# A change to a kernel

A Trainium2 kernel in raw Bass. Each change is traced through the code before it is run; then its result is given, and at the end why.

## The inputs

The reference program's inputs, by name, type and shape:

~~~text
x: float32 [32, 64, 256]
ctx_2048: float32 [32, 64, 256]
L0_xattn_Wh: float32 [2, 128, 128]
L0_xattn_wg_w: float32 [256, 256]
L0_xattn_wo_w: float32 [256, 256]
L0_xattn_gn_gamma: float32 [256]
L0_xattn_gn_beta: float32 [256]
L0_ffn_gate_w: float32 [16, 256]
L0_ffn_w_gate: float32 [16, 176, 256]
L0_ffn_w_up: float32 [16, 176, 256]
L0_ffn_w_down: float32 [16, 256, 176]
L1_ffn_gate_w: float32 [16, 256]
L1_ffn_expert_up_w: float32 [16, 352, 256]
L1_ffn_expert_down_w: float32 [16, 256, 176]
L1_ffn_shared_up_w: float32 [704, 256]
L1_ffn_shared_down_w: float32 [256, 352]
~~~

## The kernel

This version passes the check below. Parts that the changes do not touch are left out, as marked.

~~~python
from contextlib import ExitStack
import numpy as np
import concourse.bass as bass
from concourse import mybir
F32 = mybir.dt.float32
F32R = mybir.dt.float32r
BF16 = mybir.dt.bfloat16
I32 = mybir.dt.int32
U32 = mybir.dt.uint32
ALU = mybir.AluOpType
ACT = mybir.ActivationFunctionType
AX = mybir.AxisListType.X
P = 128
B, S, D = 32, 64, 256
TOK = B * S
NT = TOK // P
DK = D // P
BLK = 512
NBLK = TOK // BLK
TPB = BLK // P
E = 16
HID = 176
SHARED = 352
EXPERT_SLABS = E * HID // P
# ... lines 25 to 33 left out
HPH = HEADS // DK
VW = 2 * (HD + 1)
WCOLS = 3 * DK * P
# ... lines 37 to 39 left out
PREP_FROM = 7
ROUTE_FROM = 7
HALF_HID = HID // 2
WEXP = DK * 2 * HID + 2 * D
REGION = TOK + P
DUMMY = E * REGION
ROW = D + 2 * E
NOWHERE = TOK
TILES = ((TOK - BLK) * TOPK[0] + E * (P - 1)) // P, (TOK * TOPK[1] + E * (P - 1)) // P
FIRST = 0, TILES[0]
XG, YS, META = 4, 4, 16
# ... lines 51 to 53 left out
def retention_mixture_layers(nc, x_d, ctxT_d, keys_d, vals_d, wh_d, wg_d, wo_d, gamma_d, beta_d, router_d,
# ... lines 55 to 59 left out
    with ExitStack() as ctx:
        def sb(name, shape, dt=F32):
            return ctx.enter_context(nc.sbuf_tensor(name, shape, dt))
        def sem(name):
            return ctx.enter_context(nc.semaphore(name))
# ... lines 65 to 70 left out
        offset = sb("offset", [P, 3, NT])
# ... lines 72 to 74 left out
        x_hi_at = nc.sbuf_base
        x_hi = sb("x_hi", [P, 2, DK, BLK], F32R)
        x_lo = sb("x_lo", [P, 2, DK, BLK], F32R)
        arena_at = nc.sbuf_base
        late = E * WEXP + 2 * WCOLS
        arena = sb("arena", [P, late + NT * ROW])
        big = arena[:, 0:4 * TOK]
        experts = arena[:, 0:E * WEXP]
        xT = big[:, 0:DK * TOK].rearrange("p (k n) -> p k n", k=DK)
        qT = big[:, DK * TOK:2 * DK * TOK].rearrange("p (k n) -> p k n", k=DK)
        ctxT = arena[:, 2 * DK * TOK:3 * DK * TOK].rearrange("p (k n) -> p k n", k=DK)
        val_buf = arena[:, 3 * DK * TOK:late]
        row_buf = arena[:, late:late + NT * ROW].rearrange("p (t n) -> p t n", t=NT)
        key_width = 2 * DK * HPH * S
        vals = arena[:, 2 * key_width:2 * key_width + B * PAIRS * VW].rearrange("p (b i w) -> p b i w", b=B, i=PAIRS)
        ring_at = 2 * key_width + B * PAIRS * VW
        sums = arena[:, ring_at:ring_at + RING * (SUMS - 1) * D].rearrange("p (u n d) -> p u n d", u=RING, n=SUMS - 1)
        last_sums = arena[:, 0:2 * NT * D].rearrange("p (n t d) -> p n t d", n=2, t=NT)
        w2 = nc.alloc_sbuf_tensor_at("w2", [P, 2, WCOLS], F32R, offset=arena_at + 4 * E * WEXP)
        kT = val_buf[:, 0:DK * TOK].rearrange("p (k n) -> p k n", k=DK)
        work = sb("work", [P, 8 * BLK])
        def pair_of(at, width):
            return work[:, at:at + 2 * width].rearrange("p (s n) -> p s n", s=2)
# ... lines 98 to 104 left out
        counts, tiles_of, tiles_upto, before, held = (table(E) for _ in range(5))
# ... lines 106 to 151 left out
        weights_at = nc.sbuf_base
        weights = sb("weights", [P, 2, E // HALF, BLK])
        x_third = nc.alloc_sbuf_tensor_at("x_third", [P, 2, DK, BLK], F32R, offset=weights_at)
# ... lines 155 to 161 left out
        place_idx = sb("place_idx", [P, NT, 8], U32)
        meta = sb("meta", [P, META, 2])
        zeros = sb("zeros", [P, P], BF16)
# ... lines 165 to 170 stand in the diff
        h_lo = sb("h_lo", [P, 2, BLK], F32R)
        raw = w_raw[:].rearrange("p s n -> p (s n)")
        xg = raw[:, 0:XG * D].rearrange("p (s n) -> p s n", s=XG)
# ... lines 174 to 179 stand in the diff
        bank = [psum[:, i, :] for i in range(8)]
        prep_bank = bank[5]
        def xn_of(ln, t):
            if ln == 3 or ln == 1 and t >= TPB:
                return row_buf[:, t, 0:D]
# ... lines 185 to 195 stand in the diff
            slot = j % 3
            if slot == 2:
                return x_third[:, 0], x_third[:, 1]
            return x_hi[:, slot], x_lo[:, slot]
# ... lines 200 to 208 left out
            return prep_bank[:, 0:D]
        def logits_at(ln, j):
            at = prep_bank if ln == 1 else bank[1] if j < NBLK - 1 else bank[4]
# ... lines 212 to 218 stand in the diff
            sem(n) for n in ("ident_in", "consts_in", "wh_in", "attw_in"))
        vals_in = [sem(f"vals_in{b}") for b in range(2)]
# ... lines 221 to 227 stand in the diff
            proj_done, x_added = (sem(n) for n in (
                "v_done", "v_evac", "g_done", "g_relu", "gates_ready", "o_done", "gn_var", "gn_ready", "wy_ready",
                "wyT_done", "wyT_evac", "proj_done", "x_added"))
        router_split, logits_done, z_ready, ez_ready, cwp_ready, cwT_done, cwT_evac, weights_done, weights_ready = (
            sem(n) for n in ("router_split", "logits_done", "z_ready", "ez_ready", "cwp_ready", "cwT_done", "cwT_evac",
                             "weights_done", "weights_ready"))
        w_in = [sem(f"w_in{j}") for j in range(RAW)]
        up_hi, down_hi, up_split, down_split, gate_done, up_done, down_done = (
            sem(n) for n in ("up_hi", "down_hi", "up_split", "down_split", "gate_done", "up_done", "down_done"))
        first_up_split, first_down_split = sem("first_up_split"), sem("first_down_split")
        silu_ready, sgc_ready, h_ready, h_hi_ready, h_lo_ready, y_added, yn_ready = (
            sem(n) for n in ("silu_ready", "sgc_ready", "h_ready", "h_hi_ready", "h_lo_ready", "y_added", "yn_ready"))
        keys_in = [sem(f"keys_in{j}") for j in range(3)]
        s_done, s_evac, smax_ready, shifted, probs_ready, pT_done, \
            pT_evac, pv_done, att_added = (sem(n) for n in (
                "s_done", "s_evac", "smax_ready", "shifted",
                "probs_ready", "pT_done", "pT_evac", "pv_done", "att_added"))
        dve_chain, pool_chain, out_done = sem("dve_chain"), sem("pool_chain"), sem("out_done")
        slab_in, slab_hi, slab_split, pad_in, pads_out, experts_in = (
            sem(n) for n in ("slab_in", "slab_hi", "slab_split", "pad_in", "pads_out", "experts_in"))
        mask_ready, place_done, idx_ready, counts_done, lines_ready, lines_done, ids_ready = (
            sem(n) for n in ("mask_ready", "place_done", "idx_ready", "counts_done", "lines_ready", "lines_done",
                             "ids_ready"))
        att_norm, pads_ready, last_done, last_evac = (
            sem(n) for n in ("att_norm", "pads_ready", "last_done", "last_evac"))
        rows_out = [sem(f"rows_out{j}") for j in range(NBLK)]
        sums_set, summed = sem("sums_set"), sem("summed")
        sums_in = [sem(f"sums_in{u}") for u in range(RING // 2)]
        xg_in = [sem(f"xg_in{j}") for j in range(XG)]
        ys_out = [sem(f"ys_out{j}") for j in range(YS)]
        last_clear = sem("last_clear")
        last_in = [sem(f"last_in{b}") for b in range(NBLK)]
        xt_done, xt_evac, eup_done, esilu_ready, eh_ready, eht_done, eht_evac, ey_done, ey_evac, combined = (
            sem(n) for n in ("xt_done", "xt_evac", "eup_done", "esilu_ready", "eh_ready", "eht_done", "eht_evac",
                             "ey_done", "ey_evac", "combined"))
        STEPS = EXPERT_SLABS
        SHARED_STEPS = [(k // SHARED_SLABS, k % SHARED_SLABS, STEPS + k) for k in range(NBLK * SHARED_SLABS)]
        ALL_STEPS = STEPS + NBLK * SHARED_SLABS
# ... lines 266 to 277 stand in the diff
        block = ctx.enter_context(nc.Block())
        @block.sync
        def _(sp):
            sp.dma_start(ident[:], identf_d).then_inc(ident_in, 16)
            for j in range(NBLK):
# ... lines 283 to 286 left out
                cols = slice(BLK * j, BLK * (j + 1))
                sp.dma_start(ctxT[:, :, cols], ctxT_d[:, :, cols]).then_inc(ctx_in[j], 16)
# ... lines 289 to 300 left out
            def zero_rows(sum_d, first, tiles, done):
                src = pad_d[:, 0:D].unsqueeze(1).broadcast_to([P, tiles, D])
                dst = sum_d[first:first + P * tiles, :].rearrange("(t p) d -> p t d", p=P)
# ... lines 304 to 314 left out
            sp.wait_ge(tr_done[0], NT)
# ... lines 316 to 323 left out
            for m in range(RAW, STEPS):
# ... lines 325 to 327 left out
            def send_pads(layer):
                sp.wait_ge(pads_ready, layer + 1)
                for e in range(E):
                    at = sp.value_load(ids[0:1, 3 * P + e:3 * P + e + 1], min_val=0, max_val=E * REGION - P)
                    sp.dma_start(region_d[layer][bass.ds(at, P), :], pad).then_inc(pads_out, 16)
            def load_rows(layer, i):
                if i >= XG:
                    sp.wait_ge(xt_done, i - XG + 1)
# ... lines 336 to 338 left out
                at = sp.value_load(ids[0:1, P + c:P + c + 1], min_val=0, max_val=DUMMY)
                col = sp.value_load(ids[0:1, 2 * P + c:2 * P + c + 1], min_val=D, max_val=ROW - 2)
                sp.dma_start(xg[:, i % XG, :], region_d[layer][bass.ds(at, P), 0:D]).then_inc(xg_in[i % XG], 16)
                sp.dma_start(meta[:, i % META, :], region_d[layer][bass.ds(at, P), bass.ds(col, 2)]) \
                    .then_inc(xg_in[i % XG], 16)
            def all_scattered(upto):
# ... lines 345 to 362 stand in the diff
            def load_sums(t):
                u, row = (t - TPB) % RING, slice(P * (t - TPB), P * (t - TPB + 1))
                at_least(sp, summed, t - TPB - RING // 2 + 1)
                sp.dma_start(x[:, t, :], sums_d[0][row, :]).then_inc(sums_in[u % (RING // 2)], 16)
# ... lines 367 to 387 stand in the diff
            send_pads(1)
            for j in range(NBLK):
                sp.wait_ge(rows_out[j], rows_sent(1, j))
# ... lines 391 to 393 left out
            for i in range(FIRST[1], sum(TILES)):
                load_rows(1, i)
            all_scattered(sum(TILES))
            sp.wait_ge(ey_done, sum(TILES))
# ... lines 398 to 408 left out
        def _(pool):
# ... lines 410 to 414 left out
            def norm_scale(ln, j):
                t = slice(TPB * j, TPB * (j + 1))
# ... lines 417 to 421 left out
                else:
                    below = offset[:, ln - 1, t]
# ... lines 424 to 437 left out
            def first_up(m):
                up = slice(0, 2 * DK * P)
                pool.wait_ge(up_hi, m + 1)
                pool.tensor_tensor(w_lo[:, m, up], w_raw[:, m, up], w_hi[:, m, up], ALU.subtract) \
                    .then_inc(first_up_split, 1)
            for t in range(NT):
                p = t % 2
                if t >= PREP_FROM and (t - PREP_FROM) % TPB == 0:
                    norm_scale(1, (t - PREP_FROM) // TPB)
# ... lines 447 to 457 left out
            def first_down(m):
                down = slice(2 * DK * P, WCOLS)
                pool.wait_ge(down_hi, m + 1)
                pool.tensor_tensor(w_lo[:, m, down], w_raw[:, m, down], w_hi[:, m, down], ALU.subtract) \
                    .then_inc(first_down_split, 1)
            def send_rows(ln, j, first, last):
                layer = ln // 2
                pool.wait_ge(idx_ready, nth(ln, j))
                for t in range(TPB * j + first, TPB * j + last):
# ... lines 467 to 477 left out
            for i in range(FIRST[0], FIRST[1]):
# ... lines 479 to 481 left out
                pool.wait_ge(xg_in[i % XG], 32 * (i // XG + 1))
# ... lines 483 to 487 left out
            def split_slab(m):
                hi, lo = slab_halves(m)
                pool.wait_ge(slab_hi, m + 1)
                pool.tensor_tensor(lo, w_raw[:, m, :], hi.bitcast(F32), ALU.subtract).then_inc(slab_split, 1)
# ... lines 492 to 494 left out
            for t in range(NT):
# ... lines 496 to 502 left out
                pool.tensor_tensor(sc, sc, mx, ALU.subtract).then_inc(shifted, 1)
# ... lines 504 to 516 left out
            for i in range(FIRST[1], sum(TILES)):
                pool.wait_ge(ey_evac, i + 1)
                pool.wait_ge(xg_in[i % XG], 32 * (i // XG + 1))
# ... lines 520 to 524 left out
        def _(act):
            def high(ln, t):
                act.wait_ge(tr_done[ln], t + 1)
                cols = slice(P * (t % TPB), P * (t % TPB + 1))
                act.copy(halves(ln, t // TPB)[0][:, :, cols],
                         tr_bank(ln, t).rearrange("p (k n) -> p k n", k=DK)).then_inc(tr_hi, 1)
# ... lines 531 to 534 left out
            def up_high(m):
                q, r, up = m % 2, m % RAW, slice(0, 2 * DK * P)
                act.wait_ge(w_in[r], 16 * (m // RAW) + 16)
                at_least(act, up_done, m - 1)
                act.copy(w_hi[:, q, up], w_raw[:, r, up]).then_inc(up_hi, 1)
# ... lines 540 to 553 stand in the diff
                         tr_bank(0, t).rearrange("p (k n) -> p k n", k=DK)).then_inc(tr_evac[0], 1)
                if t % TPB == TPB - 1:
                    for n in range(RH * (t // TPB), RH * (t // TPB + 1)):
                        act.wait_ge(k_done, n + 1)
                        act.copy(kT[:, n % RH, BLK * (n // RH):BLK * (n // RH + 1)], bank[4 + n % 2]).then_inc(k_evac, 1)
            for i in range(NT + 3):
                if i < NT:
                    act.wait_ge(v_done, i + 1)
                    at_least(act, o_done, i - 1)
                    act.copy(vt[:, i % 2], bank[3][:, 0:D]).then_inc(v_evac, 1)
# ... lines 564 to 572 left out
                                   scale=gn_rstd[:, p:p + 1]).then_inc(yn_ready, 1)
                if i >= 3:
                    j = i - 3
# ... lines 576 to 585 stand in the diff
                    router_exp(1, (i - 13) // TPB)
                if i == NT // 2:
                    up_high(0)
                if i == 17:
                    act.wait_ge(cwT_done, 1)
                    act.copy(cwT[:], cwT_at).then_inc(cwT_evac, 1)
                    for t in (8, 9):
                        normalise(1, t)
            for t in (10, 11):
                normalise(1, t)
            act.wait_ge(weights_done, 1)
            act.copy(weights[:, 0], psum[:, 4:6, :]).then_inc(weights_ready, 1)
            def slab_high(m):
                act.wait_ge(slab_in, 16 * SHARED_SLABS)
                act.copy(slab_halves(m)[0], w_raw[:, m, :]).then_inc(slab_hi, 1)
            for m in range(STEPS):
                q, r, down = m % 2, m % RAW, slice(2 * DK * P, WCOLS)
                if m + 1 < STEPS:
# ... lines 604 to 607 left out
                at_least(act, down_done, m - 1)
                act.copy(w_hi[:, q, down], w_raw[:, r, down]).then_inc(down_hi, 1)
                if m in (0, 1):
                    copy_pair(2 * TPB + 2 * m)
                if m in (1, 2):
                    for t in (0, 1):
                        normalise(1, 3 * TPB + 2 * (m - 1) + t)
                if m in (4, 5):
                    copy_pair(3 * TPB + 2 * (m - 4))
                act.wait_ge(h_ready, m + 1)
                act.copy(h_hi[:, q], h[:, q]).then_inc(h_hi_ready, 1)
                if m in (2, 6):
                    router_exp(1, 2 + m // 6)
            def queries(t):
                act.wait_ge(tr_done[2], t + 1)
                at_least(act, s_done, t - 1)
                act.copy(q_t[:, t % 2], tr_bank(2, t).rearrange("p (k n) -> p k n", k=DK)).then_inc(tr_evac[2], 1)
            def last_copy(t):
                act.wait_ge(last_done, t + 1)
                act.copy(xT_last[:, t], bank[4 + t % 2][:, 0:D].rearrange("p (k n) -> p k n", k=DK)) \
                    .then_inc(last_evac, 1)
            def expert_tiles(layer):
                first, last = FIRST[layer], FIRST[layer] + TILES[layer]
                for i in range(first, last + 2):
# ... lines 632 to 635 left out
                    if layer == 0 and i in (first + 10, first + 11):
                        normalise(2, i - first - 10)
                    if layer == 0 and i == last:
                        queries(0)
                    if i >= first + 2:
# ... lines 641 to 643 left out
                        act.wait_ge(xg_in[j % XG], 32 * (j // XG + 1))
# ... lines 645 to 647 left out
            for i in range(NT + 2):
                stages = [(j, stage_of(j, i)) for j in range(NBLK - 1)]
                if i >= 2:
# ... lines 651 to 653 left out
                    act.copy(probsT[:, j % 2], psum[:, 2:4, :].rearrange("p k n -> p (k n)")).then_inc(pT_evac, 1)
                for j, m in stages:
                    if m in (1, 2):
                        high(3, TPB * j + 2 * (m - 1))
# ... lines 658 to 662 left out
                if i + 2 < NT and i != 2:
                    if i == 3:
                        normalise(2, 4)
                    normalise(2, i + 2)
                if i + 1 < NT:
                    queries(i + 1)
                for j, m in stages:
                    if m in (0, 1):
                        for t in range(2 * m, 2 * m + 2):
                            normalise(3, TPB * j + t)
                    if m in (1, 2):
                        high(3, TPB * j + 2 * (m - 1) + 1)
# ... lines 675 to 679 left out
            for t in range(NT - TPB, NT):
                normalise(3, t)
            for b, m, n in SHARED_STEPS:
                q, k = n % 2, n - STEPS
# ... lines 684 to 689 left out
                if k in (6, 7):
                    high(3, 3 * TPB + 2 * (k - 6))
                act.wait_ge(h_ready, n + 1)
                act.wait_ge(down_done, n - 1)
                act.copy(h_hi[:, q], h[:, q]).then_inc(h_hi_ready, 1)
# ... lines 695 to 697 left out
                if k in (6, 7):
                    high(3, 3 * TPB + 2 * (k - 6) + 1)
# ... lines 700 to 703 left out
        def _(dve):
# ... lines 705 to 726 left out
            def normalise(t):
                if t % TPB == 0:
                    dve.wait_ge(rstd_ready[0], t // TPB + 1)
                at_least(dve, tr_done[0], t - 3)
                dve.tensor_scalar(xn_of(0, t), x[:, t, :], mean_var[:, 0, t, 0:1], rstd[:, 0, t:t + 1],
                                  ALU.subtract, ALU.mult).then_inc(xn_ready[0], 1)
            def split_routers():
                whole = router[:].rearrange("p (k e) -> p k e", e=E)
                chain(dve.tensor_copy(router_parts[:, :, 0], whole))
                dve.tensor_tensor(router_parts[:, :, 1], whole, router_parts[:, :, 0].bitcast(F32),
                                  ALU.subtract).then_inc(router_split, 1)
            def low(ln, t):
                dve.wait_ge(tr_hi, TPB * (ln // 2) + t + 1)
# ... lines 740 to 745 stand in the diff
                zj = z[:] if ln == 1 else z1[:, j]
                dve.wait_ge(logits_done, NBLK * (ln // 2) + j + 1)
                chain(dve.tensor_copy(zj, logits_at(ln, j)[:, :, 0]))
# ... lines 749 to 751 left out
                dve.tensor_tensor(zj, zj, over(zmax[:]), ALU.subtract).then_inc(z_ready, 1)
# ... lines 753 to 760 left out
            def router_groups(ln, j):
                if ln // 2 == 1:
# ... lines 763 to 771 left out
                    for g in range(GROUPS):
                        e = slice(g * E // GROUPS, (g + 1) * E // GROUPS)
# ... lines 774 to 791 left out
            def router_norm(ln, j):
                own = row_buf[:, TPB * j:TPB * (j + 1), D:ROW].rearrange("p t (e c) -> p t e c", c=2)
                if ln == 1:
                    dve.tensor_copy(own[:, :, :, 0].bitcast(I32),
                                    over(places[:, C_TOKEN + TPB * j:C_TOKEN + TPB * (j + 1)]))
                    chain(dve.tensor_copy(own[:, :, :, 1], cw[:]))
                else:
                    chain(dve.tensor_reduce(zsum[:], cw[:], AX, ALU.add))
                    chain(dve.tensor_scalar(zsum[:], zsum[:], 1e-20, None, ALU.add))
                    chain(dve.reciprocal(zrec[:], zsum[:]))
                    dve.tensor_copy(own[:, :, :, 0].bitcast(I32),
                                    over(places[:, C_ROW + TPB * j:C_ROW + TPB * (j + 1)]))
                    chain(dve.tensor_tensor(own[:, :, :, 1], cw[:], over(zrec[:]), ALU.mult))
            def row_places(ln, j):
                dve.wait_ge(place_done, nth(ln, j))
                own = mask[:, TPB * j:TPB * (j + 1)]
                chain(dve.tensor_tensor(placed[:], place_at(ln, j), own, ALU.mult))
                for t in range(TPB):
                    last = dve.max(place_top[:, t, :], placed[:, t, :])
                chain(last)
                dve.tensor_scalar(place_idx[:, TPB * j:TPB * (j + 1)], place_top[:], -1.0, None,
                                  ALU.add).then_inc(idx_ready, 1)
            def weight_parts():
                parts = [cwp[:, :, E * k:E * (k + 1)] for k in range(3)]
                chain(dve.tensor_copy(parts[0], cw[:]))
                chain(dve.tensor_tensor(z[:], cw[:], parts[0], ALU.subtract))
                chain(dve.tensor_copy(parts[1], z[:]))
                dve.tensor_tensor(parts[2], z[:], parts[1], ALU.subtract).then_inc(cwp_ready, 1)
            for j in range(NBLK):
                dve.wait_ge(x_in[j], 16)
                norm_stats(0, j)
                if j != 1:
                    for t in range(TPB * max(j - 1, 0), TPB * max(j, 1)):
                        normalise(t)
            for t in range(NT - TPB, NT):
                normalise(t)
# ... lines 828 to 840 left out
            for a in range(2):
                rows = slice(S * a, S * (a + 1))
# ... lines 843 to 845 left out
            for i in range(NT + 3):
# ... lines 847 to 860 left out
                if i >= 3:
                    j = i - 3
                    dve.wait_ge(proj_done, j + 1)
# ... lines 864 to 871 stand in the diff
                    router_softmax(1, (i - 13) // TPB)
                if i in (14, 18):
                    router_choose(1, (i - 14) // TPB)
# ... lines 875 to 885 left out
            def tables_rest():
# ... lines 887 to 892 left out
                chain(dve.tensor_tensor(row_at, number, base_at, ALU.subtract))
# ... lines 894 to 904 left out
            def add_sum(n):
                through = STEPS + SHARED_SLABS * n
                b = max(n - 1, 0)
                dve.wait_ge(down_done, through)
                xs = x[:, TPB * b:TPB * (b + 1), :].rearrange("p (k t) d -> p k (t d)", k=2)
                dve.tensor_tensor(xs, xs, psum[:, 6:8, :], ALU.add).then_inc(y_added, 1)
            def split_up(m):
                up = slice(0, 2 * DK * P)
                dve.wait_ge(up_hi, m + 1)
                dve.tensor_tensor(w_lo[:, m % 2, up], w_raw[:, m % RAW, up], w_hi[:, m % 2, up].bitcast(F32),
                                  ALU.subtract).then_inc(up_split, 1)
            def split_down(m):
                down = slice(2 * DK * P, WCOLS)
# ... lines 918 to 925 stand in the diff
                if 2 <= m + 1 < STEPS:
                    split_up(m + 1)
                dve.wait_ge(silu_ready, m + 1)
                dve.tensor_tensor(sgc[:, q], sg[:, q], weights[:, 0, m // HALF_SLABS], ALU.mult).then_inc(sgc_ready, 1)
                dve.wait_ge(up_done, m + 1)
                dve.wait_ge(sgc_ready, m + 1)
# ... lines 932 to 937 stand in the diff
                    router_softmax(1, 2 + m // 7)
                if m in (4, 8):
                    router_choose(1, 2 + m // 8)
                if m in (5, 9):
                    router_norm(1, 2 + m // 9)
                    row_places(1, 2 + m // 9)
# ... lines 944 to 950 left out
                at_least(dve, down_done, m - 1)
                dve.tensor_tensor(h_lo[:, q], h[:, q], h_hi[:, q].bitcast(F32), ALU.subtract).then_inc(h_lo_ready, 1)
            def expert_tiles(layer):
                first, last = FIRST[layer], FIRST[layer] + TILES[layer]
                for i in range(first - 1, last + 1):
# ... lines 956 to 959 left out
                    if layer == 0 and i == first - 1:
                        add_sum(0)
                        dve.wait_ge(y_added, 1)
                    if layer == 0 and first < i <= first + TPB:
                        tile_stats(2, i - first - 1)
                    if i >= first + 1:
# ... lines 966 to 969 left out
                    if first <= i < last:
# ... lines 971 to 985 left out
            for i in range(NT + 2):
                stages = [(j, stage_of(j, i)) for j in range(NBLK - 1)]
                for j, m in stages:
                    if m == 6:
                        row_places(3, j)
                    if m in (1, 2):
                        low(3, TPB * j + 2 * (m - 1))
                if i < NT:
                    dve.wait_ge(s_done, i + 1)
# ... lines 995 to 1013 left out
                for t in TAKEN.get(i, ()):
                    take_sums(t)
                for j, m in stages:
                    if m in (1, 2):
                        low(3, TPB * j + 2 * (m - 1) + 1)
# ... lines 1019 to 1023 left out
                    if m == 5:
                        router_choose(3, j)
                        router_norm(3, j)
# ... lines 1027 to 1029 left out
            for b, m, n in SHARED_STEPS:
                q, k = n % 2, n - STEPS
# ... lines 1032 to 1039 left out
                if k == 1:
                    router_choose(3, 2)
                    router_norm(3, 2)
                if k == 2:
                    router_shift(3, 3)
                    row_places(3, 2)
# ... lines 1046 to 1049 left out
                if k == 4:
                    router_norm(3, 3)
                if k == 5:
                    row_places(3, 3)
                    tables_start(1)
                    tables_rest()
                if k in (6, 7):
                    low(3, 3 * TPB + 2 * (k - 6))
# ... lines 1058 to 1060 left out
                dve.wait_ge(down_done, n - 1)
                dve.tensor_tensor(h_lo[:, q], h[:, q], h_hi[:, q].bitcast(F32), ALU.subtract).then_inc(h_lo_ready, 1)
                if k in (6, 7):
                    low(3, 3 * TPB + 2 * (k - 6) + 1)
            add_sum(NBLK)
            expert_tiles(1)
            for b in range(NBLK):
                part = slice(TPB * b, TPB * (b + 1))
# ... lines 1069 to 1072 left out
        def _(pe):
            def transposes(ln, t):
                pe.wait_ge(xn_ready[ln], t + 1)
                at_least(pe, tr_evac[ln], t if ln else t - 3)
                for k in range(DK):
                    last = pe.transpose(tr_bank(ln, t)[:, P * k:P * (k + 1)],
                                        xn_of(ln, t)[:, P * k:P * (k + 1)], ident[:])
                last.then_inc(tr_done[ln], 1)
# ... lines 1081 to 1084 left out
            def logits(ln, t):
                layer, j, i = ln // 2, t // TPB, t % TPB
                pe.wait_ge(tr_evac[ln], t + 1)
                tile = slice(P * i, P * (i + 1))
                out = logits_at(ln, j)[:, i]
                w = [router_parts[:, layer * DK + k] for k in range(DK)]
                hi, lo = halves(ln, j)
                pe.matmul(out, hi[:, 0, tile], w[0], start=True, stop=False)
                for k in range(DK):
                    pe.matmul(out[:, 0], lo[:, k, tile], w[k][:, 0], start=False, stop=False)
                last = pe.matmul(out, hi[:, 1, tile], w[1], start=False, stop=True)
                if i == TPB - 1:
# ... lines 1097 to 1103 stand in the diff
                                            xn_of(1, t + u)[:, P * k:P * (k + 1)], ident[:])
                last.then_inc(tr_done[1], 2)
            def native_logits(j):
                pe.wait_ge(tr_evac[1], TPB * (j + 1))
                at_least(pe, idx_ready, j - 1)
                for t in range(TPB):
                    for k in range(DK):
                        last = pe.matmul(logits_at(1, j)[:, t, 0], xT_routed[:, t, P * k:P * (k + 1)],
                                         router[:, E * k:E * (k + 1)], start=k == 0, stop=k == DK - 1)
                last.then_inc(logits_done, 1)
# ... lines 1114 to 1123 left out
            def places_of(ln, j):
                pe.wait_ge(mask_ready, nth(ln, j))
                at_least(pe, idx_ready, nth(ln, j) - 1)
                out = place_at(ln, j)
                def add(to, lhsT, what, start=False, stop=False):
                    return pe.matmul(to, lhsT, what, start=start, stop=stop, skip_group_check=True)
                add(out, ones, bases.unsqueeze(1).broadcast_to([P, TPB, E]), start=True)
                for t in range(TPB if ln == 1 else 0, TPB * j):
                    add(out, ones, mask[:, t].unsqueeze(1).broadcast_to([P, TPB, E]))
                for i in range(TPB - 1):
                    add(out[:, i + 1:], ones,
                        mask[:, TPB * j + i].unsqueeze(1).broadcast_to([P, TPB - 1 - i, E]))
                add(out, upto, mask[:, TPB * j:TPB * (j + 1)], stop=True).then_inc(place_done, 1)
            def total_counts(ln):
                first = TPB if ln == 1 else 0
                pe.wait_ge(idx_ready, nth(ln, NBLK - 1) if ln == 1 else nth(ln, NBLK - 3))
                for t in range(first, NT):
                    last = pe.matmul(bank[5][:, TPB * E:TPB * E + E], ones, mask[:, t], start=t == first, stop=t == NT - 1)
# ... lines 1142 to 1160 left out
            pe.wait_ge(tr_evac[0], NT)
            for n in range(RH * NBLK):
                hd, cols = n // NBLK, slice(BLK * (n % NBLK), BLK * (n % NBLK + 1))
                at_least(pe, q_evac, n - 1)
                pe.matmul(bank[2 + n % 2], wh[:, hd, :], xT[:, hd, cols], start=True, stop=True).then_inc(q_done, 1)
            pe.wait_ge(q_evac, RH * NBLK)
            pe.wait_ge(k_evac, RH * NBLK)
            for hd in range(RH):
                for b in range(B):
                    seq = slice(S * b, S * (b + 1))
# ... lines 1171 to 1173 left out
            def values_and_gate(i):
                tile = slice(P * i, P * (i + 1))
# ... lines 1176 to 1183 left out
            def half(m, out, base):
                for k in range(DK):
                    w = slice(base + P * k, base + P * (k + 1))
                    last = three(out, (w_hi[:, m % 2, w], w_lo[:, m % 2, w]), (x_hi[:, 0, k], x_lo[:, 0, k]),
# ... lines 1188 to 1193 stand in the diff
                half(0, bank[2], DK * P).then_inc(up_done, 1)
            values_and_gate(0)
            pe.wait_ge(ret_attn, 1)
            pe.matmul(bank[7][:, 0:RH * S], dup, attn, start=True, stop=True).then_inc(ret_dup, 1)
            for i in range(NT + 4):
# ... lines 1199 to 1216 left out
                if 4 <= i:
                    p = (i - 4) % 2
                    pe.wait_ge(wyT_evac, i - 3)
                    at_least(pe, x_added, i - 5)
                    for k in range(DK):
# ... lines 1222 to 1231 stand in the diff
                if i == 16:
                    native_logits(1)
                if i == 17:
                    pe.wait_ge(z_ready, 2)
                    combine_weights()
# ... lines 1237 to 1243 stand in the diff
                if m < 2:
                    pe.wait_ge(first_down_split, m + 1)
                else:
# ... lines 1247 to 1251 left out
                for t in range(TPB):
                    tile = slice(P * t, P * (t + 1))
# ... lines 1254 to 1257 left out
                    last = pe.matmul(out, h_lo[:, q, tile], right[0], start=False, stop=m == STEPS - 1,
                                     skip_group_check=True)
                last.then_inc(down_done, 1)
            pe.wait_ge(x_added, NT)
            for m in range(STEPS):
# ... lines 1263 to 1265 left out
                elif m > 1:
                    pe.wait_ge(up_split, m - 1)
                at_least(pe, silu_ready, m - 1)
# ... lines 1269 to 1274 stand in the diff
                if m == 5:
                    places_of(1, 2)
                    transpose_pair(3 * TPB + 2)
                if m == 9:
                    places_of(1, 3)
# ... lines 1280 to 1287 stand in the diff
                    pe.wait_ge(weights_ready, 1)
                    transpose_pair(2 * TPB)
                if m == 4:
# ... lines 1291 to 1295 left out
            down(STEPS - 1)
            def expert_tiles(layer):
                first, end = FIRST[layer], FIRST[layer] + TILES[layer]
                at = {}
                for i in range(first - 1, end + 2):
                    if i + 1 < end:
                        t = i + 1
                        pe.wait_ge(xg_in[t % XG], 32 * (t // XG + 1))
                        at_least(pe, xt_evac, t - 1)
                        for k in range(DK):
                            last = pe.transpose(bank[t % 2][:, P * k:P * (k + 1)], xg[:, t % XG, P * k:P * (k + 1)],
# ... lines 1307 to 1311 left out
                    if first <= i < end:
                        pe.wait_ge(xt_evac, i + 1)
                        at_least(pe, eh_ready, i - 1)
                        c = i - first
                        at[i] = pe.value_load(ids[0:1, c:c + 1], min_val=0, max_val=(E - 1) * WEXP)
                        for k in range(DK):
                            last = pe.matmul(bank[2 + i % 2][:, 0:2 * HID], xTe[:, i % 2, P * k:P * (k + 1)],
                                             experts[:, bass.ds(at[i] + 2 * HID * k, 2 * HID)],
                                             start=k == 0, stop=k == DK - 1)
                        last.then_inc(eup_done, 1)
                    if first <= i - 1 < end:
# ... lines 1323 to 1329 left out
                    if first <= i - 2:
# ... lines 1331 to 1333 left out
                        if j == first:
                            pe.wait_ge(y_added, 1 + NBLK * layer)
                        for k in range(2):
                            last = pe.matmul(bank[6 + j % 2][:, 0:D], hTe[0:HALF_HID, j % 2, P * k:P * (k + 1)],
                                             experts[0:HALF_HID, bass.ds(at[j] + (2 * DK * HID + D * k), D)],
# ... lines 1339 to 1341 left out
            pe.wait_ge(silu_ready, STEPS)
            pe.wait_ge(h_ready, STEPS)
# ... lines 1344 to 1346 left out
            for i in range(NT + 2):
                stages = [(j, stage_of(j, i)) for j in range(NBLK - 1)]
                for j, m in stages:
                    if m == 6:
                        pe.wait_ge(att_norm, i - 2)
                        places_of(3, j)
                    if m in (1, 2):
                        pe.wait_ge(tr_evac[2], min(i + 1, NT))
                        transposes(3, TPB * j + 2 * (m - 1))
                if i < NT:
                    p = i % 2
                    pe.wait_ge(keys_in[key_slot(i)], keys_loaded(i))
                    keys = keys_at(i).rearrange("p (g b n) -> p g b n", g=DK, b=2)
                    pe.wait_ge(tr_evac[2], i + 1)
                    at_least(pe, s_evac, i - 1)
                    for g in range(DK):
                        out = bank[4 + 2 * p + g]
                        pe.matmul(out, identb[:], cbig[:], start=True, stop=False, skip_group_check=True)
                        for b in range(2):
                            q = slice(S * b, S * (b + 1))
# ... lines 1367 to 1369 left out
                    last.then_inc(s_done, 1)
                sent = max([0] + [TPB * j + min(2 * m, TPB) - (m < 3) for j, m in stages if m >= 1])
                at_least(pe, tr_evac[3], sent)
                if i + 1 < NT:
                    transposes(2, i + 1)
                for j, m in stages:
                    if m in (2, 3):
                        pe.wait_ge(att_norm, i - 2)
                        for t in range(2 * (m - 2), 2 * (m - 2) + 2):
                            logits(3, TPB * j + t)
                if i >= 2:
# ... lines 1381 to 1385 left out
                    shifts = sum(m >= 4 for _, m in stages)
                    if shifts > 0:
                        pe.wait_ge(z_ready, NBLK + shifts)
                    placed_blocks = sum(m >= 6 for _, m in stages)
                    if placed_blocks > 0:
                        pe.wait_ge(idx_ready, NBLK - 1 + placed_blocks)
                    for b in range(2):
                        for n in range(PAIRS):
                            q = slice(P * n + S * b, P * n + S * (b + 1))
# ... lines 1395 to 1397 left out
                for j, m in stages:
                    if m in (1, 2):
                        pe.wait_ge(tr_evac[2], min(i + 2, NT))
# ... lines 1401 to 1410 left out
            def slab_up(m, base, out, j):
                hi, lo = slab_halves(m)
                xs = halves(3, j)
                for k in range(DK):
                    w = slice(base + P * k, base + P * (k + 1))
                    last = three(out, (hi[:, w], lo[:, w]), (xs[0][:, k], xs[1][:, k]), k == 0, k == DK - 1)
                return last
            def slab_down(b, m, n):
# ... lines 1419 to 1426 left out
                for t in range(TPB):
                    tile = slice(P * t, P * (t + 1))
# ... lines 1429 to 1434 left out
                last.then_inc(down_done, 1)
# ... lines 1436 to 1442 left out
            def last_logits():
                pe.wait_ge(last_evac, TPB)
                for t in range(TPB):
                    for k in range(DK):
                        at = E * (DK + k)
                        last = pe.matmul(logits_at(3, 3)[:, t, 0], xT_last[:, t, k], router[:, at:at + E],
# ... lines 1449 to 1451 left out
            for t in (2, 3):
                logits(3, 2 * TPB + t)
            for b, m, n in SHARED_STEPS:
                q, k = n % 2, n - STEPS
                pe.wait_ge(slab_split, m + 1)
                pe.wait_ge(silu_ready, n - 1)
                if m == 0:
                    pe.wait_ge(tr_evac[3], TPB * (b + 1))
# ... lines 1460 to 1467 left out
                if k == 5:
                    places_of(3, 3)
# ... lines 1470 to 1491 left out
def masks():
    f = np.float32
    gam = (1.0 - f(2.0) ** (-5.0 - np.arange(RH, dtype=f))).astype(f)
    at = np.arange(S, dtype=f)
# ... lines 1496 to 1507 left out
    at = np.arange(P)
# ... lines 1509 to 1587 left out
~~~

## The check

Each version is built for the chip and then run in the instruction-level simulator with its race detector on. The run must end, and the outputs must be finite and agree with the reference within bounds. A version can fail by a data race, a semaphore race, a deadlock, NaN or inf, wrong values, a read of memory that it has not written, or a refusal by the build. The simulator fills memory that was never written with NaN and refuses most reads of bytes that still belong to an earlier tile.

## Change 1, to the kernel above

~~~diff
--- before.py
+++ after.py
@@ -165,6 +165,7 @@
         pad = xn[:, 1].rearrange("p t n -> p (t n)")[:, 0:ROW]
         w_raw = sb("w_raw", [P, RAW, WCOLS])
         sel = sb("sel", [P, E // HALF, P], BF16)
+        keys_1_at = nc.sbuf_base
         w_hi = sb("w_hi", [P, 2, WCOLS], F32R)
         w_lo = sb("w_lo", [P, 2, WCOLS], F32R)
         h_hi = sb("h_hi", [P, 2, BLK], F32R)
@@ -174,6 +175,8 @@
         ys = raw[:, XG * D:(XG + YS) * D].rearrange("p (s n) -> p s n", s=YS)
         xTe, hTe = (raw[:, (XG + YS + 2 * n) * D:(XG + YS + 2 * n + 2) * D].rearrange("p (s n) -> p s n", s=2)
                     for n in range(2))
+        keys_1 = nc.alloc_sbuf_tensor_at("keys_1", [P, key_width], F32, offset=keys_1_at)
+        keys_2 = nc.alloc_sbuf_tensor_at("keys_2", [P, key_width], F32, offset=x_hi_at)
         xT_routed = nc.alloc_sbuf_tensor_at("xT_routed", [P, TPB, D], F32, offset=x_hi_at + 4 * DK * BLK)
         xT_last = raw[:, 0:TPB * D].rearrange("p (t k n) -> p t k n", t=TPB, k=DK)
         psum = ctx.enter_context(nc.psum_tensor("psum", [P, 8, 512], F32))
@@ -185,11 +188,11 @@
             return xn[:, t // 2 % 2 if ln == 0 else 0, t % 2]
         def place_at(ln, j):
             first = PAIRS * VW + TPB * 2 * E if ln == 3 and j < 2 else 0
-            return bank[3 if (ln, j) == (1, 1) else 1 if ln == 3 and j < 2 else 5][:, first:first + TPB * E].rearrange("p (t e) -> p t e", t=TPB)
+            return bank[1 if ln == 3 and j < 2 else 5][:, first:first + TPB * E].rearrange("p (t e) -> p t e", t=TPB)
         def nth(ln, j):
             return j if ln == 1 else NBLK + j
         def native(ln, j):
-            return ln == 1 and j > 0 or ln == 3 and j == NBLK - 1
+            return ln == 1 or ln == 3 and j == NBLK - 1
         def stage_of(j, i):
             return i - TPB * j - ROUTE_FROM
         def halves(ln, j):
@@ -212,7 +215,7 @@
             return at[:, PAIRS * VW:PAIRS * VW + TPB * 2 * E].rearrange("p (t k e) -> p t k e", t=TPB, k=2)
         cwT_at = prep_bank.bitcast(BF16)[:, 0:BLK]
         def pair_bank(t):
-            return bank[5] if t // TPB == 1 else bank[4]
+            return bank[5] if t // TPB < 2 else bank[4]
         x_in = [sem(f"x_in{j}") for j in range(NBLK)]
         ctx_in = [sem(f"ctx_in{j}") for j in range(NBLK)]
         ident_in, consts_in, wh_in, attw_in = (
@@ -221,7 +224,7 @@
         var_ready, rstd_ready, xn_ready, tr_done, tr_evac = (
             [sem(f"{n}{ln}") for ln in range(4)]
             for n in ("var_ready", "rstd_ready", "xn_ready", "tr_done", "tr_evac"))
-        memset_done, tr_hi = sem("memset_done"), sem("tr_hi")
+        memset_done, tr_hi, x_split = sem("memset_done"), sem("tr_hi"), sem("x_split")
         q_done, k_done, q_evac, k_evac, ret_scores, ret_attn, ret_dup, ret_diag = (
             sem(n) for n in ("q_done", "k_done", "q_evac", "k_evac", "ret_scores", "ret_attn", "ret_dup", "ret_diag"))
         v_done, v_evac, g_done, g_relu, gates_ready, o_done, gn_var, gn_ready, wy_ready, wyT_done, wyT_evac, \
@@ -266,12 +269,13 @@
         def rows_sent(layer, j):
             return 16 * TPB * sum(TOPK[n] for n in range(layer + 1) if n == 1 or j > 0)
         def key_slot(t):
-            return t % 3 if t < TPB else 1 + t % 2
+            return 0 if t < 3 else 2 - t % 2
         def keys_loaded(t):
-            return 16 * (1 + sum(key_slot(n) == key_slot(t) for n in range(t)))
+            return 48 if t < 3 else 16 * ((t - 1) // 2)
         def keys_at(t):
-            at = (late, 0, key_width)[key_slot(t)]
-            return arena[:, at:at + key_width]
+            if t < 3:
+                return (arena[:, late:late + key_width], keys_1[:], keys_2[:])[t]
+            return arena[:, key_width * (t % 2):key_width * (t % 2 + 1)]
         def at_least(eng, semaphore, value):
             if not isinstance(value, int) or value > 0:
                 eng.wait_ge(semaphore, value)
@@ -345,18 +349,20 @@
                 for u in range(YS):
                     sp.wait_ge(ys_out[u], 16 * ((upto - 1 - u) // YS + 1))
             def load_keys(t):
-                at_least(sp, s_done, max([n + 1 for n in range(t) if key_slot(n) == key_slot(t)], default=0))
+                if t > 4:
+                    sp.wait_ge(s_done, t - 1)
                 sp.dma_start(keys_at(t), keys_d[t]).then_inc(keys_in[key_slot(t)], 16)
             send_pads(0)
             for j in range(1, NBLK):
                 sp.wait_ge(rows_out[j], rows_sent(0, j))
             sp.wait_ge(pads_out, 16 * (E + 2))
             sp.wait_ge(down_split, STEPS - 2)
+            sp.wait_ge(down_done, STEPS)
             sp.wait_ge(ids_ready, 1)
             for i in range(FIRST[0], FIRST[1]):
                 load_rows(0, i)
-                if i == XG:
-                    load_keys(0)
+                if i in (XG, 2 * XG, 3 * XG):
+                    load_keys(i // XG - 1)
             def load_values(b):
                 n = B // NBLK
                 sp.dma_start(vals[:, n * b:n * (b + 1)], vals_d[b]).then_inc(vals_in[min(b, 1)], 16)
@@ -367,21 +373,23 @@
                 for n in range(1, SUMS):
                     sp.dma_start(sums[:, u, n - 1, :], sums_d[n][row, :]).then_inc(sums_in[u % (RING // 2)], 16)
             sp.wait_ge(ey_done, TILES[0])
-            load_keys(1)
-            load_values(0)
             all_scattered(FIRST[1])
             for t in range(TPB, 2 * TPB):
                 load_sums(t)
-            load_keys(2)
-            for t in range(3, NT):
+            load_values(0)
+            load_keys(3)
+            load_keys(4)
+            for t in range(8, 11):
+                load_sums(t)
+            for t in range(5, NT):
                 load_keys(t)
-                if 2 < t < 2 + NBLK:
-                    load_values(t - 2)
                 if t == 5:
                     for m in range(SHARED_SLABS):
                         sp.dma_start(w_raw[:, m, :], w1_d[m]).then_inc(slab_in, 16)
-                if t + 5 < NT:
-                    load_sums(t + 5)
+                if t - 4 < NBLK:
+                    load_values(t - 4)
+                if t + 6 < NT:
+                    load_sums(t + 6)
             sp.wait_ge(att_added, NT)
             for e in range(E):
                 load_experts(e, wexp_d)
@@ -540,14 +548,24 @@
             def normalise(ln, t):
                 if t % TPB == 0:
                     act.wait_ge(rstd_ready[ln], t // TPB + 1)
-                if ln == 1 and t < TPB or ln == 2:
-                    at_least(act, tr_done[ln], t - 1)
+                if ln == 1 and t < TPB:
+                    at_least(act, tr_done[1], t // 2 * 2)
+                if ln == 2:
+                    at_least(act, tr_done[2], t - 1)
                 act.activation(xn_of(ln, t), x[:, t, :], ACT.Identity, bias=offset[:, ln - 1, t:t + 1],
                                scale=rstd[:, ln, t:t + 1]).then_inc(xn_ready[ln], 1)
             def copy_pair(t):
                 act.wait_ge(tr_done[1], t + 2)
+                if t >= TPB:
+                    act.wait_ge(x_split, 2)
                 act.copy(xT_routed[:, t % TPB:t % TPB + 2], pair_bank(t).rearrange("p (u n) -> p u n", u=2)) \
                     .then_inc(tr_evac[1], 2)
+            def high_pair(t):
+                act.wait_ge(tr_evac[1], t + 2)
+                cols = slice(P * t, P * (t + 2))
+                act.copy(x_hi[:, 0, :, cols].rearrange("p k (u n) -> p k u n", u=2),
+                         xT_routed[:, t:t + 2].rearrange("p u (k n) -> p k u n", k=DK)).then_inc(tr_hi, 2)
+            NORMALISED = {7: (0,), 8: (1,), 9: (2, 3), 10: (4,), 11: (5,), 12: (6, 7)}
             for t in range(NT):
                 act.wait_ge(tr_done[0], t + 1)
                 act.copy(xT[:, :, P * t:P * (t + 1)],
@@ -576,10 +594,12 @@
                     act.wait_ge(wyT_done, j + 1)
                     at_least(act, proj_done, j - 1)
                     act.copy(wyT[:, j % 2], bank[4][:, 0:D]).then_inc(wyT_evac, 1)
-                if PREP_FROM < i <= PREP_FROM + TPB:
-                    high(1, i - PREP_FROM - 1)
-                if PREP_FROM <= i < PREP_FROM + 2 * TPB:
-                    normalise(1, i - PREP_FROM)
+                if i in (10, 11):
+                    copy_pair(2 * (i - 10))
+                for t in NORMALISED.get(i, ()):
+                    normalise(1, t)
+                if i in (11, 12):
+                    high_pair(2 * (i - 11))
                 if i in (14, 15):
                     copy_pair(TPB + 2 * (i - 14))
                 if i in (13, 17):
@@ -740,6 +760,13 @@
                 (hi, lo), cols = halves(ln, t // TPB), slice(P * (t % TPB), P * (t % TPB + 1))
                 dve.tensor_tensor(lo[:, :, cols], tr_bank(ln, t).rearrange("p (k n) -> p k n", k=DK),
                                   hi[:, :, cols].bitcast(F32), ALU.subtract).then_inc(tr_evac[ln], 1)
+            def low_pair(t):
+                dve.wait_ge(tr_hi, t + 2)
+                cols = slice(P * t, P * (t + 2))
+                dve.tensor_tensor(x_lo[:, 0, :, cols].rearrange("p k (u n) -> p k u n", u=2),
+                                  xT_routed[:, t:t + 2].rearrange("p u (k n) -> p k u n", k=DK),
+                                  x_hi[:, 0, :, cols].bitcast(F32).rearrange("p k (u n) -> p k u n", u=2),
+                                  ALU.subtract).then_inc(x_split, 1)
             def over(a, n=E):
                 return a.unsqueeze(2).broadcast_to([P, TPB, n])
             def router_shift(ln, j):
@@ -864,8 +891,8 @@
                     dve.tensor_tensor(x[:, j, :], x[:, j, :], bank[6 + j % 2][:, 0:D], ALU.add).then_inc(x_added, 1)
                     dve.wait_ge(x_added, j + 1)
                     tile_stats(1, j)
-                if PREP_FROM < i <= PREP_FROM + TPB:
-                    low(1, i - PREP_FROM - 1)
+                if i in (12, 13):
+                    low_pair(2 * (i - 12))
                 if i in (12, 16):
                     router_shift(1, (i - 12) // TPB)
                 if i in (13, 17):
@@ -918,8 +945,6 @@
                 dve.wait_ge(down_hi, m + 1)
                 dve.tensor_tensor(w_lo[:, m % 2, down], w_raw[:, m % RAW, down], w_hi[:, m % 2, down].bitcast(F32),
                                   ALU.subtract).then_inc(down_split, 1)
-            router_norm(1, 1)
-            row_places(1, 1)
             dve.wait_ge(weights_ready, 1)
             for m in range(STEPS):
                 q = m % 2
@@ -932,6 +957,9 @@
                 dve.tensor_tensor(h[:, q], sgc[:, q], bank[2 + q], ALU.mult).then_inc(h_ready, 1)
                 if m >= 2:
                     split_down(m)
+                if m == 0:
+                    router_norm(1, 1)
+                    row_places(1, 1)
                 if m in (2, 6):
                     router_shift(1, 2 + m // 6)
                 if m in (3, 7):
@@ -1097,7 +1125,7 @@
                     last.then_inc(logits_done, 1)
             def transpose_pair(t):
                 pe.wait_ge(xn_ready[1], t + 2)
-                pe.wait_ge(tr_evac[1], t)
+                at_least(pe, tr_evac[1], t)
                 for u in range(2):
                     for k in range(DK):
                         last = pe.transpose(pair_bank(t)[:, D * u + P * k:D * u + P * (k + 1)],
@@ -1188,6 +1216,7 @@
                                  k == 0, k == DK - 1)
                 return last
             def first_gate():
+                pe.wait_ge(x_split, 2)
                 pe.wait_ge(first_up_split, 1)
                 half(0, bank[0], 0).then_inc(gate_done, 1)
             def first_half_up():
@@ -1222,10 +1251,10 @@
                         last = pe.matmul(bank[6 + p][:, 0:D], wyT[:, p, P * k:P * (k + 1)], wo[:, k, :],
                                          start=k == 0, stop=k == DK - 1)
                     last.then_inc(proj_done, 1)
-                if PREP_FROM + 1 < i <= PREP_FROM + 1 + TPB:
-                    logits(1, i - PREP_FROM - 2)
-                if PREP_FROM < i <= PREP_FROM + TPB:
-                    transposes(1, i - PREP_FROM - 1)
+                if i in (9, 10):
+                    transpose_pair(2 * (i - 9))
+                if i == 12:
+                    native_logits(0)
                 if i in (14, 15):
                     pe.wait_ge(z_ready, 1)
                     transpose_pair(TPB + 2 * (i - 14))
@@ -1237,7 +1266,6 @@
                     first_gate()
                 if i == 18:
                     first_half_up()
-            places_of(1, 1)
             spread_weights()
             def down(m):
                 q = m % 2
@@ -1269,6 +1297,7 @@
                 if m > 0:
                     half(m, bank[q], 0).then_inc(gate_done, 1)
                 if m == 1:
+                    places_of(1, 1)
                     transpose_pair(2 * TPB + 2)
                 if m in (2, 6):
                     native_logits(2 + m // 6)
@@ -1280,8 +1309,6 @@
                 if m == 14:
                     turn_lines(0)
                 at_least(pe, h_ready, m - 1)
-                if m == 1:
-                    pe.wait_ge(idx_ready, 1)
                 if m > 0:
                     half(m, bank[2 + q], DK * P).then_inc(up_done, 1)
                 if m == 0:
~~~

### Trace

1. Hunks in order.
- `keys_1_at` is taken before `w_hi`. `keys_1` aliases `w_hi` onward and `keys_2` aliases `x_hi`.
- `place_at(1,1)` moves from bank 3 to bank 5. `native(1,0)` becomes true.
- `pair_bank` for tiles 0..3 becomes bank 5. A new semaphore `x_split` appears.
- `key_slot`, `keys_loaded` and `keys_at` change.
- SP adds `down_done` >= STEPS, loads keys 0..2 at i = 4, 8, 12, and reorders the value and sum loads.
- ACT gets new waits in `normalise` and `copy_pair`, plus `high_pair` and the `NORMALISED` schedule.
- DVE gets `low_pair`, and `router_norm(1,1)` with `row_places(1,1)` moves into m == 0.
- PE uses `transpose_pair(0)` and `transpose_pair(2)` at i = 9, 10 and `native_logits(0)` at i = 12. `places_of(1,1)` moves to m == 1, the `idx_ready` wait goes, and `first_gate` waits `x_split`.

2. Key aliases. `probsT` copies 1024 PSUM words addressed by `P * n`, which suggests PAIRS = 8, 16 heads, HPH = 8 and `key_width` = 2048 (8192 B). `x_hi` is 2*2*512*4 = 8192 B, an exact fit. `w_hi` is 2*768*4 = 6144 B, so `keys_1` also takes 2048 B of `w_lo`. Is either area still being read? `sp.wait_ge(down_done, STEPS)` is 22, after PE's last `half` and `down`. Writers and split readers of these halves precede PE through the split waits. For x, `x_split` does the same. `high(3,0)` first writes `x_hi[:,0]` at i = 8, while tile 2 is scored at i = 2. Slabs are loaded after `load_keys(5)` waits `s_done` >= 4. The printed accesses are ordered.

3. Key counts. Tiles 0..2 use slot 0 and each waits for 48, the full sum of three DMAs. Tile 3: slot 1, 16. Tile 4: slot 2, 16. Tile 5: slot 1, 32. Tile 15: slot 1, 16*7 = 112, and odd tiles 3..15 number seven. Reuse at t = 5 waits `s_done` >= 4, so tile 3 has been scored; t = 15 waits 14, so tile 13 has. Requiring the full DMA count follows the Trainium skill's DMA page. This closes.

4. SP order. Can `load_sums(8..10)` before `load_keys(5)` block it? Taking RING = 8, tile 10 needs `summed` >= 3. `normalise(2,4)` at ACT i = 3 waits the block's rstd, so tiles 4..7 should already be taken, without keys 5. At t = 6, `load_sums(12)` needs 5 takes. `normalise(2,8)` at i = 6 similarly needs block 2 taken. Values 1..3 now go out at t = 5, 6, 7. TAKEN and the value waits are left out, and no cycle shows in the printed lines.

5. Moved places. Bank 5 held the weights, and PE waits `weights_ready` at m == 0 before reaching m == 1. DVE at m = 0 waits `place_done`. PE reaches `places_of(1,1)` after the gate of m = 1, which needs nothing later from DVE m = 0. `native_logits(2)` then waits `idx_ready` >= 1. The removed wait guarded bank 3, which no longer holds places. This closes.

6. Pair path. `xn` slots: `normalise(1,2)` and `normalise(1,3)` wait `tr_done[1]` >= 2, and that increment is 2 after pair 0. `copy_pair(0)` at i = 10 brings `tr_evac` to 2, `copy_pair(2)` at i = 11 to 4. `high_pair` brings `tr_hi` to 2 and 4, so the offset 4 + t + 1 in `low(3,t)` still holds. `low_pair` gives `x_split` 1 then 2, and `copy_pair(4)` waits 2 before overwriting `xT_routed`. `native_logits(0)` waits `tr_evac` >= 4; its reads precede the later transposes on PE, whose matmuls complete in program order per the skill's tensor-engine page. This closes.

7. `NORMALISED` against the producer of rstd. Before, tile 4 was normalised at ACT i = 7 + 4 = 11. Now `10: (4,)`. `normalise` has `if t % TPB == 0: act.wait_ge(rstd_ready[ln], t // TPB + 1)`, so ACT i = 10 waits `rstd_ready[1]` >= 2. Pool issues `norm_scale(1, 1)` at t = 11 by the unchanged test `(t - PREP_FROM) % TPB == 0`. It covers tiles 4..7 and so needs the statistics of tile 7.

8. Who supplies tile 7? DVE at i = 10 has j = 7, waits `proj_done` >= 8, then runs `tile_stats(1, 7)`. That projection is PE i = 11, since p uses i - 4 = 7, and it waits `wyT_evac` >= 8. ACT supplies this at i = 10 before `normalise`, so that link alone is open.

9. Can PE reach the projection in i = 11 while ACT sits inside i = 10? The value product has one bank: ACT evacuates `bank[3][:, 0:D]` once per iteration as the first act of iteration i, giving `v_evac` = i + 1. `values_and_gate(0)` stands before the PE loop, so iteration i appears to produce tile i + 1. Nothing after the projection in the loop body calls it in the printed lines, so the call lies in the part before it. Writing v of tile 12 over bank 3 at PE i = 11 would need `v_evac` >= 12, which is ACT i = 11. ACT is stopped in i = 10 with `v_evac` = 11.

10. Test this against block 0. ACT i = 7 waits rstd of block 0, needing tile 3, whose projection is PE i = 7. PE i = 7 writes v of tile 8 and needs `v_evac` >= 8, which ACT i = 7 gave before normalising. That works. In the old code tile 4 at i = 11 also works: PE i = 11 needs `v_evac` 12, already given. The new position is one iteration earlier than either.

11. The cycle would be: ACT i = 10 on `rstd_ready[1]` → Pool t = 11 → DVE i = 10 on `proj_done` 8 → PE i = 11 on `v_evac` 12 → ACT i = 11. Pool's body at t = 10 must also finish first, and it may need a later ACT result. The call inside PE's loop and Pool's body are left out, so the last link is strongly indicated but not printed.

12. Weighing. Aliases, key counts, bank 5 and `x_split` close on printed waits. The early `normalise(1, 4)` is the place that does not: it asks for a scale whose inputs seem to depend on ACT's next iteration. If the link holds it stops on every schedule, before any output. The forecast is a deadlock, with real doubt because of the unprinted call.

Verdict before the run: it deadlocks (chance of passing: 39 in 100).

### Result

The version passed the check. It also gave the right result on a Trainium2 chip.

## Why change 1 passed

A near version failed with a data race:

~~~text
RaceCondition: Single-core race (core 0)
READ(xT_routed_53) without proper synchronization with prior op WRITE(xT_routed_53) which is Activation instruction #76, but this READ is only synchronized with Activation instructions through #75.
Prior Instruction I-7639 : ACT TensorCopy out=[dt.float32@xT_routed_53_set+512:[[1024, 128], [1, 512]]] in=[dt.float32@psum_set+2560:[[4096, 128], [1, 512]]]  update:S[tr_evac1]+=2
Current Instruction I-7656 : ACT TensorCopy out=[dt.float32r@x_hi_set+256:[[2048, 128], [512, 2], [1, 256]]] in=[dt.float32@xT_routed_53_set+512:[[1024, 128], [128, 2], [256, 2], [1, 128]]]  update:S[tr_hi]+=2
~~~

From that version to this one:

~~~diff
--- before.py
+++ after.py
@@ -562,4 +562,5 @@
                     .then_inc(tr_evac[1], 2)
             def high_pair(t):
+                act.wait_ge(tr_evac[1], t + 2)
                 cols = slice(P * t, P * (t + 2))
                 act.copy(x_hi[:, 0, :, cols].rearrange("p k (u n) -> p k u n", u=2),
~~~

The place where the near version broke is `high_pair`. It reads `xT_routed` on ACT, the same engine whose `copy_pair` wrote it. `act.wait_ge(tr_evac[1], t + 2)` keeps it right: `copy_pair(0)` raises the count to 2 and `copy_pair(2)` to 4, so `high_pair(2)` waits for 4.

The near version lacks only that line. Its I-7639 writes `xT_routed` at +512 from PSUM at +2560, which is 5 * 512, bank 5: `copy_pair(2)`. I-7656 writes `x_hi` at +256: `high_pair(2)`. The message calls ACT synchronized through #75 only, not #76.

The first pair has another path. `transpose_pair(2)` waits `tr_evac[1]` at 2, and `copy_pair(2)` waits `tr_done[1]` at 4 before `high_pair(0)` is issued.

The deciding rule, from the message, is that queue order does not order a read after a write on ACT. The Trainium skill's VectorE page supports it: it reports stale same-engine reads on VectorE, and for a ScalarE accumulator output used as the next `scale`. The near version on a chip: not run.

`x_split` then protects the reuse. `copy_pair(4)` and `first_gate` both wait for 2, reached after both `low_pair` subtractions.

The trace in hindsight. Steps 9 and 11 went wrong. Step 9 held that "iteration i appears to produce tile i + 1", and so that PE i = 11 needs `v_evac` at 12. Only `values_and_gate(0)` before the loop is printed; the argument of the call inside it is not. With `values_and_gate(i)`, PE i = 11 would need only `v_evac` 11, which ACT i = 10 has given. The printed code therefore established no cycle, and the successful runs refute the claimed one. Which form the call takes remains unshown. Step 10 rests on the same unprinted assumption where it says that PE i = 7 writes v of tile 8 and that PE i = 11 needs `v_evac` 12, so its comparison with block 0 and the old code was no independent test.

Step 8's printed link holds: ACT copies `wyT` for tile 7 before `normalise(1, 4)`.

Step 6 closed the pair path by counting `tr_evac`, `tr_hi` and `x_split`, but never asked what orders `high_pair`'s read after `copy_pair`'s write on the same engine. The line `act.wait_ge(tr_evac[1], t + 2)` was printed and should have been named as the closing line. Step 4's `RING` = 8 was also assumed.

To carry over. When a change adds an ACT instruction that reads an SBUF buffer written by an earlier ACT copy, find the completion wait between them, directly or through another engine, or an explicit drain, for each pair separately. A deadlock forecast needs every link of its cycle in printed waits.
